# A change to a kernel

A Trainium2 kernel in raw Bass. Each change is traced through the code before it is run; then its result is given, and at the end why.

## The inputs

From the reference program:

~~~python
kernel_name = 'mk_gps_d2_gnn_r8_f8d8bc'
~~~

The reference program's inputs, by name, type and shape:

~~~text
x: float32 [6250, 256]
src: int32 [100000]
dst: int32 [100000]
edge_type_4: int32 [100000]
edge_type_8: int32 [100000]
L0_gnn_weights: float32 [4, 4, 256, 256]
L0_gnn_roots: float32 [4, 256, 256]
L0_gnn_biases: float32 [4, 256]
L0_gnn_ln_gamma: float32 [4, 256]
L0_gnn_ln_beta: float32 [4, 256]
L0_mix_Wqkv: float32 [768, 256]
L0_mix_ln1_g: float32 [256]
L0_mix_ln1_b: float32 [256]
L0_mix_W1: float32 [256, 256]
L0_mix_b1: float32 [256]
L0_mix_W2: float32 [256, 256]
L0_mix_b2: float32 [256]
L0_mix_ln2_g: float32 [256]
L0_mix_ln2_b: float32 [256]
L0_ffn_attention_mask: float32 [8, 1, 1, 512]
L0_ffn_wr: float32 [256, 1]
L0_ffn_br: float32 [1]
L0_ffn_w1: float32 [256, 1024]
L0_ffn_b1: float32 [1024]
L0_ffn_w2: float32 [1024, 256]
L0_ffn_b2: float32 [256]
L1_gnn_weight: float32 [8, 256, 256]
L1_gnn_gamma: float32 [256]
L1_gnn_beta: float32 [256]
L1_mix_wq: float32 [256, 256]
L1_mix_wk: float32 [256, 256]
L1_mix_wv: float32 [256, 256]
L1_mix_wo: float32 [256, 256]
L1_mix_bo: float32 [256]
L1_mix_ln_k_g: float32 [64]
L1_mix_ln_k_b: float32 [64]
L1_mix_ln_v_g: float32 [64]
L1_mix_ln_v_b: float32 [64]
L1_ffn_Wr: float32 [256, 8]
L1_ffn_br: float32 [8]
L1_ffn_W1: float32 [8, 256, 512]
L1_ffn_b1: float32 [8, 512]
L1_ffn_W2: float32 [8, 512, 256]
L1_ffn_b2: float32 [8, 256]
L1_ffn_gamma: float32 [256]
L1_ffn_beta: float32 [256]
~~~

## The kernel

This version passes the check below. Parts that the changes do not touch are left out, as marked.

~~~python
from contextlib import ExitStack
import concourse.bass as bass
from concourse import mybir
ALU = mybir.AluOpType
ACT = mybir.ActivationFunctionType
AX = mybir.AxisListType
F32 = mybir.dt.float32
BF16 = mybir.dt.bfloat16
I32 = mybir.dt.int32
ds = bass.ds
P = 128
N = 6250
D = 256
KH = D // P
E = 100000
NT = -(-N // P)
GT = 7
NG = NT // GT
NP = NT * P
LAST = N - (NT - 1) * P
GR = GT * P
# ... lines 22 to 32 stand in the diff
EP = 125
EC = E // EP
# ... lines 35 to 41 stand in the diff
    def plan(self, banks, rounds):
        base = list(self.used)
# ... lines 44 to 55 left out
def group(resident, g):
    return resident[:, ds(g * (GT * D), GT * D)].rearrange("p (k c) -> p k c", c=D)
def tile_of(resident, g, k, a=0, w=D):
# ... lines 59 to 65 stand in the diff
    eng.reg_load([reg], c.order[0:1, ds(j, 1)])
    return eng.snap(reg, min_val=0, max_val=NT - 1)
def gate(eng, c):
    eng.sem_inc(c.gates[str(eng.engine)], 1)
def transposed(pe, c, src, turn, j0, g, ready=None):
    for h in range(KH):
        for n, (k0, m) in enumerate(CH):
# ... lines 73 to 75 left out
            for k in range(k0, k0 + m):
                last = c.nc.tensor.transpose(c.bank[b][:, (k - k0) * P:(k - k0 + 1) * P], src(k, h), c.ident[:])
            last.then_inc(c.bank_full[b], 1)
def evacuate_transposed(act, c, dst, turn, j0, g, done):
    for h in range(KH):
        for n, (k0, m) in enumerate(CH):
            b, t = turn(j0 + 2 * h + n, g)
            act.wait_ge(c.bank_full[b], t)
            c.nc.scalar.copy(dst[:, h, k0 * P:(k0 + m) * P], c.bank[b][:, 0:m * P]).then_inc(c.bank_free[b], 1)
    act.wait_ge(c.bank_free[b], t + 1)
    act.sem_inc(done, 1)
def stats(dve, c, src, g, s_bn, s_mv):
    for k in range(GT):
        c.nc.vector.bn_stats(c.bn[:, k, :], src(k)).then_inc(s_bn, 1)
# ... lines 90 to 128 left out
        ins = c.nc.vector.tensor_scalar(dst(k), src(k), c.mv[:, k, 0:1], c.rs[:, k:k + 1], ALU.subtract, ALU.mult)
# ... lines 130 to 132 left out
def carver(resident, size=NT * D):
    at = [0]
# ... lines 135 to 146 left out
class Phase:
    def __init__(self, nc, name):
        self.nc, self.name, self.held, self.stack = nc, name, [], ExitStack()
    def sem(self, name):
        self.held.append(self.nc.alloc_semaphore(f"{self.name}_{name}"))
        return self.held[-1]
    def sems(self, names):
        return [self.sem(n) for n in names.split()]
    def sb(self, name, shape, dtype=F32):
        return self.stack.enter_context(self.nc.sbuf_tensor(f"{self.name}_{name}", shape, dtype))
# ... lines 157 to 162 left out
def edge_tables(nc, c, src, dst, et4, et8):
    with Phase(nc, "edges") as ph:
        sb, sem = ph.sb, ph.sem
# ... lines 166 to 170 left out
        cnt = sb("cnt", [P, NT], F32)
        cnt_i = sb("cnt_i", [P, NT], I32)
        nst = sb("nst", [P, NT], F32)
# ... lines 174 to 184 left out
        e0 = sb("e0", [P, SB], F32)
        e0_i = sb("e0_i", [P, SB], I32)
# ... lines 187 to 193 stand in the diff
        valid = c.agg[:, SB * 4 * P:SB * 5 * P].rearrange("p (b s) -> p b s", b=SB)
        row8 = sb("row8", [P, SB * P], I32)
        cut_xn, cut_agg = carver(c.xn[:, SB * 4 * P:], NT * D - SB * 4 * P), carver(c.agg[:, SB * 5 * P:], NT * D - SB * 5 * P)
        of_rel = [cut_xn(EC)[0:EP] for _ in range(REL0)]
        ahead, behind = [cut_agg(EC)[0:EP] for _ in range(REL0)], [cut_agg(EC)[0:EP] for _ in range(REL0)]
        in_first, in_last, own, part, hit = (cut_xn(EC)[0:EP] for _ in range(5))
# ... lines 200 to 202 left out
        upper, lower = sb("upper", [EP, EP], F32), sb("lower", [EP, EP], F32)
        meets = sb("meets", [EP, 4, EP], F32)
        run_counts = sb("run_counts", [EP, 2, REL0], F32)
# ... lines 206 to 213 stand in the diff
        s_ends, s_turned, s_meet, s_extra = (sem(n) for n in ("ends_spread", "ends_turned", "meetings_made", "extras_made"))
        turn = c.ledger.plan([b for b in range(7)] + [7], 1)
        with nc.Block() as block:
            @block.sync
            def _(sp):
                for to, of in ((e_src, src), (e_dst, dst), (e_t4, et4), (e_t8, et8)):
                    sp.dma_start(to[:], of.rearrange("(p n) -> p n", p=EP)).then_inc(s_in, 16)
                sp.wait_ge(s_rec, 4 + 1)
                sp.dma_start(rec_d[0:E, :].rearrange("(p n) f -> p n f", p=EP), e_rec[:]).then_inc(s_recd, 16)
                sp.dma_start(rec_d[E:RECN, :], e_tail[:]).then_inc(s_recd, 16)
                sp.wait_ge(s_ti, 1)
# ... lines 225 to 234 stand in the diff
                nc.gpsimd.iota(step_no[:], [[P, SB]], base=0, channel_multiplier=1,
                               allow_small_or_imprecise_dtypes=True).then_inc(s_iota, 1)
                nc.gpsimd.iota(slot_no[:], [[1, P]], base=0, channel_multiplier=0,
                               allow_small_or_imprecise_dtypes=True).then_inc(s_iota, 1)
                pool.wait_ge(s_recd, 32)
                pool.wait_ge(s_e0, 1)
                for b in range(SB):
                    nc.gpsimd.indirect_dma_start(
                        out=rows[:, b, :], out_offset=None, in_=rec_d,
                        in_offset=bass.IndirectOffsetOnAxis(ap=e0_i[:, b:b + 1], axis=0)).then_inc(s_gat, 16)
            @block.vector
            def _(dve):
                v = nc.vector
                done = [0]
                def then(ins):
                    done[0] += 1
                    ins.then_inc(s_v, 1)
                    dve.wait_ge(s_v, done[0])
# ... lines 253 to 257 left out
                v.tensor_copy(ends_row[:], ends[:].unsqueeze(2).to_broadcast([EP, 2, EP])).then_inc(s_ends, 1)
# ... lines 259 to 271 left out
                v.scalar_tensor_tensor(meets[:, 0, :], first_row, ends[:, 1:2], upper[:], ALU.is_equal, ALU.mult).then_inc(s_meet, 1)
                v.scalar_tensor_tensor(meets[:, 1, :], first_row, ends[:, 0:1], lower[:], ALU.is_equal, ALU.mult).then_inc(s_meet, 1)
                v.scalar_tensor_tensor(meets[:, 2, :], last_row, ends[:, 1:2], upper[:], ALU.is_equal, ALU.mult).then_inc(s_meet, 1)
                v.scalar_tensor_tensor(meets[:, 3, :], last_row, ends[:, 0:1], lower[:], ALU.is_equal, ALU.mult).then_inc(s_meet, 1)
# ... lines 276 to 289 left out
                v.reciprocal(e_rec[:, :, 3].bitcast(F32), own).then_inc(s_rec, 1)
                v.scalar_tensor_tensor(e_rec[:, :, 0], e_t4[:], float(NP), e_src[:], ALU.mult, ALU.add).then_inc(s_rec, 1)
                v.scalar_tensor_tensor(e_rec[:, :, 1], e_t8[:], float(NP), e_src[:], ALU.mult, ALU.add).then_inc(s_rec, 1)
                v.tensor_copy(e_rec[:, :, 2], e_dst[:]).then_inc(s_rec, 1)
                for t in range(1, NT + 1):
                    if t > 1:
                        dve.wait_ge(s_below, t)
                    v.tensor_scalar(hit[:], e_dst[:], float(P * t), 0.0, ALU.is_lt, ALU.add,
                                    accum_out=below[:, t:t + 1]).then_inc(s_below, 1)
# ... lines 299 to 307 stand in the diff
                then(v.scalar_tensor_tensor(key[:], cnt[:], 64.0, no, ALU.mult, ALU.add))
                then(v.tensor_tensor(pairs, over_inner(key[:]), over_outer(key[:]), ALU.is_le))
# ... lines 310 to 313 left out
                then(v.tensor_scalar(over_all[:], rank[:], float(NT), float(1 << 20), ALU.is_equal, ALU.mult))
                then(v.tensor_tensor(incl[:], incl[:], over_all[:], ALU.add))
                then(v.tensor_tensor(pairs, over_inner(rank[:]), over_outer(c.iota[:, 1:NT + 1]), ALU.is_equal))
# ... lines 317 to 323 stand in the diff
                wide = lambda a: a.unsqueeze(1).to_broadcast([P, SB, NT])
                num = step_no[:].unsqueeze(2).to_broadcast([P, SB, NT])
# ... lines 326 to 334 left out
                then(v.tensor_scalar(e0[:], e0[:], float(E), None, ALU.min))
                v.tensor_copy(e0_i[:], e0[:]).then_inc(s_e0, 1)
                then(v.tensor_tensor(left[:], end_f[:], e0[:], ALU.subtract))
# ... lines 338 to 346 stand in the diff
                    for f in (0, 1):
# ... lines 348 to 354 left out
                for b in range(SB):
                    bb, t = turn(1 + b if b < 6 else 7, 0)
                    dve.wait_ge(c.bank_full[bb], t)
                    for f, to in enumerate((c.row4, row8, c.local, c.weight)):
                        ins = v.tensor_copy(to[:, b * P:(b + 1) * P], c.bank[bb][:, f * P:(f + 1) * P])
# ... lines 360 to 365 stand in the diff
                pe.wait_ge(s_ends, 1)
                for n in range(2):
                    ins = nc.tensor.transpose(c.bank[6][0:EP, n * P:n * P + EP], ends_row[:, n, :], c.ident[0:EP, 0:EP])
                ins.then_inc(s_turned, 1)
                pe.wait_ge(s_meet, 4)
                for n in range(2):
                    to = c.bank[7][0:EP, n * REL0:(n + 1) * REL0]
# ... lines 373 to 384 left out
class EdgeSum:
# ... lines 386 to 461 stand in the diff
        for hook in hooks:
            hook(s)
    return after
# ... lines 465 to 469 left out
class Post:
    def __init__(self, nc, c, ph, cut, scratch, vecs, w):
# ... lines 472 to 474 left out
        (self.s_bn, self.s_mv, self.s_root, self.s_u1, self.s_u2, self.s_neg, self.s_exp, self.s_elu, self.s_new, self.s_kept,
         self.s_turned, self.s_xt, self.s_prod, self.s_out, self.s_base) = (ph.sem(f"post_{n}") for n in (
            "partial", "variance", "root_steps", "scaled", "normal", "negative_part", "exp", "elu", "state_made", "state_kept",
            "turned", "xt", "products", "evicted", "base_made"))
        self.s_store = [ph.sem(f"post_stored{j}") for j in range(2)]
    def vector(self, dve, n, t, cols, last=False):
        v, c = self.nc.vector, self.c
# ... lines 482 to 488 stand in the diff
                gate(dve, c)
# ... lines 490 to 512 left out
            if s == 14 and not last:
                dve.wait_ge(self.s_prod, n * 3 - 2)
                v.tensor_tensor(agg, c.bank[1][:, 0:D], self.vecs[:, 2, :], ALU.add).then_inc(self.s_base, 1)
        return after
    def exponential(self, act, n):
        act.wait_ge(self.s_u2, n)
        gate(act, self.c)
        self.nc.scalar.activation(self.ex, self.u, ACT.Relu, scale=-1.0).then_inc(self.s_neg, 1)
        act.wait_ge(self.s_neg, n)
        gate(act, self.c)
        self.nc.scalar.activation(self.ex, self.ex, ACT.Exp, scale=-1.0).then_inc(self.s_exp, 1)
    def tensor(self, pe, n):
        c, t = self.c, self.nc.tensor
        def after(s):
            if s == 11:
                pe.wait_ge(self.s_new, n)
                pe.wait_ge(self.s_out, n * 2)
                gate(pe, c)
                for h in range(KH):
                    ins = t.transpose(c.bank[3][:, h * P:(h + 1) * P], self.xs[:, h * P:(h + 1) * P], c.ident[:])
                ins.then_inc(self.s_turned, 1)
            if s == 12:
                pe.wait_ge(self.s_xt, n)
                pe.wait_ge(self.s_base, n)
                for h in range(KH):
                    ins = t.matmul(c.bank[1][:, 0:D], self.xt[:, h, :], self.w[:, h, REL0 * D:], start=(h == 0), stop=(h == KH - 1))
                ins.then_inc(self.s_prod, 1)
            if s in (13, 14, 15, 16):
                j, h = (s - 13) // KH, (s - 13) % KH
                if s == 15:
                    pe.wait_ge(self.s_base, n + 1)
                ins = t.matmul(c.bank[3 - 2 * j][:], self.xt[:, h, :], self.w[:, h, j * 512:(j + 1) * 512],
                               start=(h == 0), stop=(h == KH - 1))
                if h == KH - 1:
                    ins.then_inc(self.s_prod, 1)
# ... lines 548 to 555 left out
    def way_out(self, act, n, j):
        act.wait_ge(self.s_store[j], n * 16)
        act.wait_ge(self.s_prod, n * 3 + (j - 1))
        self.nc.scalar.copy(self.outs[:, j, :], self.c.bank[3 - 2 * j][:]).then_inc(self.s_out, 1)
# ... lines 560 to 565 left out
class Keys0:
    cols = 1
# ... lines 568 to 570 left out
        self.wt, self.xt, self.er, self.rr, self.v1 = cut(KH, 2 * D), cut(KH, P), cut(D), cut(D), cut(KH, P + 4)
# ... lines 572 to 586 left out
    def sums(self, start, stop):
        return self.nc.tensor.matmul(self.c.bank[2][:, 0:KH * (P + 1)], self.c.ones[:], self.zero, start=start, stop=stop)
# ... lines 589 to 612 left out
    def tensor(self, pe, i, first, second):
        c, t = self.c, self.nc.tensor
        def after(s):
            if s == 3 and first:
                pe.wait_ge(self.s_xt, i * 16 + 16)
                pe.wait_ge(self.s_act, i * 3 + 1)
                gate(pe, c)
                for h in range(KH):
                    ins = t.matmul(c.bank[0][:], self.xt[:, h, :], self.wt[:, h, :], start=(h == 0), stop=(h == KH - 1))
                ins.then_inc(self.s_mm, 1)
            if s == 10 and first:
                pe.wait_ge(self.s_k, i + 1)
                pe.wait_ge(self.s_real, i + 1)
                for h in range(KH):
                    ins = t.matmul(c.bank[2][:, h * (P + 1):(h + 1) * (P + 1)], self.er[:, h * P:(h + 1) * P],
                                   self.v1[:, h, 0:P + 1], start=False, stop=False)
                ins.then_inc(self.s_sum, 1)
# ... lines 630 to 638 left out
    def vector(self, dve, i, first, second):
        v, c = self.nc.vector, self.c
        def after(s):
            if s == 6 and first:
                dve.wait_ge(self.s_act, i * 3 + 4)
                v.scalar_tensor_tensor(self.er, self.er, 1.0, self.rr, ALU.min, ALU.add).then_inc(self.s_k, 1)
                gate(dve, c)
                v.tensor_copy(self.v1[:, :, P:P + 1], c.real[:, ds(i, 1)].unsqueeze(1).to_broadcast([P, KH, 1]))\
                    .then_inc(self.s_real, 1)
        return after
class RowsBehind:
    cols = 2
# ... lines 651 to 680 left out
        self.nc.scalar.activation(self.u, self.u, ACT.Identity, bias=self.shift[:, 0:1], scale=self.rs[:, 0:1])\
# ... lines 682 to 692 left out
class Attend(RowsBehind):
# ... lines 694 to 699 left out
        self.s_x, self.s_q, self.s_den, self.s_rec = (ph.sem(f"attend_{n}") for n in ("loaded", "queries", "denominators", "reciprocals"))
# ... lines 701 to 729 left out
    def tensor(self, pe, i, first, second):
        c, t = self.c, self.nc.tensor
        def after(s):
            if s == 3 and first:
                pe.wait_ge(self.s_xt, i * 16 + 16)
                pe.wait_ge(self.s_act, i * 2 + 1)
                gate(pe, c)
                self.by_columns(self.wq)
            if s == 10 and first:
                pe.wait_ge(self.s_q, i + 1)
                pe.wait_ge(self.s_u, i + 1)
                for h in range(KH):
                    ins = t.matmul(c.bank[2][:, h * (P + 4):(h + 1) * (P + 4)], self.et[:, h, :], self.kv[:, h, :],
                                   start=True, stop=True)
                ins.then_inc(self.s_mm2, 1)
# ... lines 745 to 755 left out
    def vector(self, dve, i, first, second):
        v, c = self.nc.vector, self.c
        def after(s):
# ... lines 759 to 770 left out
            if s == 12 and first:
                both = c.bank[2][:, 0:KH * (P + 4)].rearrange("p (s m) -> p s m", s=KH)
# ... lines 773 to 789 left out
class Feed(RowsBehind):
# ... lines 791 to 828 left out
    def tensor(self, pe, i, first, second):
        c, t = self.c, self.nc.tensor
        def after(s):
            if s == 2 and first:
                pe.wait_ge(self.s_dma, i * 16 + 16)
                pe.wait_ge(self.s_act, i * 2 + 1)
                gate(pe, c)
                self.turn(pe, self.x, c.bank[0])
            if s == 5 and first:
                pe.wait_ge(self.s_xt, i + 1)
                self.by_columns(self.w1)
            if s == 9 and first:
                pe.wait_ge(self.s_act, i * 2 + 3)
                pe.wait_ge(self.s_u, i + 1)
                for h in range(KH):
                    ins = t.matmul(c.bank[2][:, 0:D], self.ht[:, h, :], self.w2[:, h, :], start=(h == 0), stop=(h == KH - 1))
                ins.then_inc(self.s_mm2, 1)
# ... lines 846 to 860 left out
    def vector(self, dve, i, first, second):
        v, c = self.nc.vector, self.c
        def after(s):
# ... lines 864 to 887 left out
def gnn0(nc, c, a):
    W, roots = a["L0_gnn_weights"], a["L0_gnn_roots"]
    with Phase(nc, "gnn0") as ph:
        sb = ph.sb
        msg = sb("msg", [P, SLOTS, D], F32)
# ... lines 893 to 898 stand in the diff
        outs = flat_msg[:, 0:6 * 2 * D].rearrange("p (o n) -> p o n", o=6)
# ... lines 900 to 906 stand in the diff
        s_store = [ph.sem(f"tables_stored{o}") for o in range(6)]
# ... lines 908 to 914 left out
        LASTL = DEPTH - 1
        with nc.Block() as block:
            @block.sync
            def _(sp):
# ... lines 919 to 923 left out
                def vectors(l, bias):
                    for j, (n, at) in enumerate((("L0_gnn_ln_gamma", l), ("L0_gnn_ln_beta", l), ("L0_gnn_biases", bias))):
                        sp.dma_start(vecs[:, j, :], a[n][at:at + 1, :].to_broadcast([P, D])).then_inc(s_vec, 16)
# ... lines 927 to 930 left out
                with sp.Fori(0, NG) as g:
                    for k in range(GT):
                        at = g * GR + k * P
# ... lines 934 to 1030 left out
            def _(act):
# ... lines 1032 to 1035 left out
                def prepare(n, g):
# ... lines 1037 to 1039 left out
                    nc.scalar.copy(stage[:, 0:m * D], c.xn[:, ds(g * (GT * D) + k0 * D, m * D)]).then_inc(s_stage, 1)
# ... lines 1041 to 1046 left out
                def way_out(n, g):
                    k0, m = CH[n]
                    for k in range(k0, k0 + m):
                        for j in range(2):
                            b, t = turn(3 * k + j, g)
                            o = ways[2 * k + j]
                            act.wait_ge(s_store[o], stored(2 * k + j, g))
                            act.wait_ge(c.bank_full[b], t)
                            nc.scalar.copy(outs[:, o, :], c.bank[b][:]).then_inc(s_out, 1)
                            act.wait_ge(s_out, g * (2 * GT) + (2 * k + j + 1))
                            act.sem_inc(c.bank_free[b], 1)
                act.sem_inc(post.s_kept, 1)
                act.sem_inc(post.s_out, 2)
# ... lines 1060 to 1065 left out
                prepare(1, NG - 1)
                way_out(0, NG - 1)
# ... lines 1068 to 1093 stand in the diff
                    pool.wait_ge(s_store[o], NG * per[o] * 16 + 16)
                for l in range(DEPTH):
                    if l:
                        for j in range(2):
                            pool.wait_ge(post.s_store[j], l * NT * 16 + 16)
# ... lines 1099 to 1102 left out
            def _(dve):
                dve.wait_ge(s_vec, 48)
                with dve.Fori(0, NG) as g:
                    for k in range(GT):
                        b, t = turn(3 * k + 2, g)
                        dve.wait_ge(c.bank_full[b], t)
                        nc.vector.tensor_tensor(tile_of(c.agg, g, k), c.bank[b][:, 0:D], vecs[:, 2, :], ALU.add).then_inc(s_root, 1)
                        dve.wait_ge(s_root, g * GT + (k + 1))
                        dve.sem_inc(c.bank_free[b], 1)
                dve.sem_inc(post.s_base, 1)
# ... lines 1113 to 1117 left out
                for l, work in enumerate(behind):
                    work.begin_vector(dve)
                    dve.wait_ge(post.s_base, l * NT + 1)
                    gate(dve, c)
                    edges.vector(dve, l * NT, work.vector(dve, 0, True, False))
# ... lines 1123 to 1129 stand in the diff
                dve.wait_ge(post.s_base, LASTL * NT + 1)
                gate(dve, c)
# ... lines 1132 to 1138 stand in the diff
def spread(dram_vec, n=D):
    return dram_vec.rearrange("(a n) -> a n", a=1).to_broadcast([P, n])
def weights0(nc, c, a, wt):
    nat = c.agg[:, 0:10 * D].rearrange("p (b i) -> p b i", i=D)
    with Phase(nc, "weights0") as ph:
        s_in, = ph.sems("natural_in")
# ... lines 1145 to 1168 left out
def norm0(nc, c, wt):
    with Phase(nc, "norm0") as ph:
        s_bn, s_mv, s_rs, s_tmp, s_nrm, s_out = ph.sems("partial variance rstd sum normal weights_parked")
        with nc.Block() as block:
            @block.sync
            def _(sp):
                sp.dma_start(c.wt_d, wt[:]).then_inc(s_out, 16)
                sp.wait_ge(s_out, 16)
            @block.gpsimd
            def _(pool):
                with pool.Fori(0, NG) as g:
                    rstd(pool, c, g, s_mv, s_rs, s_tmp)
            @block.vector
            def _(dve):
                with dve.Fori(0, NG) as g:
                    stats(dve, c, lambda k: tile_of(c.res, g, k), g, s_bn, s_mv)
                    normalise(dve, c, lambda k: tile_of(c.xn, g, k), lambda k: tile_of(c.res, g, k), g, s_rs, s_nrm)
# ... lines 1186 to 1239 left out
        s_in, s_x1, s_bn, s_mv, s_rs, s_tmp, s_nrm, s_sc, s_scb, s_base, s_yb, s_y = ph.sems(
            "weights_in sum_made partial variance rstd sum normal score score_biased base_made y_biased y_scaled")
# ... lines 1242 to 1301 left out
def select(nc, c, score, take):
    ROUNDS = 64
    with Phase(nc, "select") as ph:
        lo, hi, mid, cnt, up, dn, top = (ph.sb(n, [P, 1]) for n in ("lo", "hi", "mid", "cnt", "up", "dn", "top"))
        junk, above, equal, off, off2, lim = (ph.sb(n, [P, NT]) for n in ("junk", "above", "equal", "off", "off2", "lim"))
        before = ph.sb("before", [P, P])
# ... lines 1308 to 1329 left out
                def then(ins):
                    done[0] += 1
                    ins.then_inc(s_v, 1)
                    dve.wait_ge(s_v, done[0])
# ... lines 1334 to 1378 left out
        s_in, = ph.sems("natural_in")
# ... lines 1380 to 1403 left out
def tables1(nc, c, a, take):
    W = a["L1_gnn_weight"]
    with Phase(nc, "tables1") as ph:
# ... lines 1407 to 1409 left out
        s_in, s_xt, s_half, s_half2, s_xtu, s_copy, s_x2, s_bn, s_mv, s_rs, s_tmp, s_nrm, s_msk = ph.sems(
            "weights_in xt halves_made other_halves_made xt_used copied x_made partial variance rstd sum normal masked")
# ... lines 1412 to 1414 left out
        with nc.Block() as block:
            @block.sync
            def _(sp):
# ... lines 1418 to 1423 left out
                with sp.Fori(0, NG) as g:
                    for k in range(GT):
                        at = ds(g * GR + k * P, P)
# ... lines 1427 to 1480 left out
            def _(dve):
                v = nc.vector
                def norm(g):
# ... lines 1484 to 1493 left out
                    last = stage[:, GT - 1, :]
# ... lines 1495 to 1507 left out
class Keys1:
    HD, NH = 64, 8
    def __init__(self, nc, c, ph, wt):
        self.nc, self.c, self.wt = nc, c, wt
# ... lines 1512 to 1520 left out
    def scalar(self, act, i, first, second):
        if first:
            self.stage(act, i)
        if second:
            act.wait_ge(self.s_sum, i)
            act.wait_ge(self.s_rs, i)
            for n in range(self.NH):
                self.nc.scalar.activation(self.hat[:, n, :], self.c.bank[1][:, n * self.HD:(n + 1) * self.HD], ACT.Identity,
                                          bias=self.shift[:, n:n + 1], scale=self.rs[:, n:n + 1]).then_inc(self.s_hat, 1)
# ... lines 1530 to 1560 left out
    def sums(self, pe, i):
        t, c = self.nc.tensor, self.c
        flat = self.hat[:].rearrange("p i e -> p (i e)")
        pe.wait_ge(self.s_hat, (i + 1) * self.NH + 1)
        for s in range(KH):
            vs = flat[:, D + s * P:D + (s + 1) * P]
            t.matmul(c.bank[2][:, s * P:(s + 1) * P], vs, flat[:, s * P:(s + 1) * P], start=False, stop=False)
            t.matmul(c.bank[2][:, D + s:D + s + 1], vs, c.ones[:, 0:1], start=False, stop=False)
        t.matmul(c.bank[3][:, 0:D], c.ones[:], flat[:, 0:D], start=False, stop=False).then_inc(self.s_sum, 1)
    def tensor(self, pe, i, first, second):
        def after(s):
            if s == 1 and first:
                self.turn(pe, i)
            if s == 8 and second:
                self.sums(pe, i - 1)
            if s == 10 and first:
                self.keys(pe, i)
# ... lines 1578 to 1582 left out
    def vector(self, dve, i, first, second):
        v, c, NH = self.nc.vector, self.c, self.NH
        kv = c.bank[1][:].rearrange("p (i e) -> p i e", i=NH)
        def after(s):
            if s == 13 and first:
                dve.wait_ge(self.s_kv, i + 2)
                for n in range(NH):
                    v.bn_stats(self.bn[:, n, :], kv[:, n, :]).then_inc(self.s_bn, 1)
                dve.wait_ge(self.s_bn, (i + 1) * NH)
                gate(dve, c)
                for n in range(NH):
                    v.bn_aggr(self.mv[:, n, :], self.bn[:, n, :]).then_inc(self.s_mv, 1)
                dve.wait_ge(self.s_mv, (i + 1) * NH)
                inverse_root(dve, c, self.rs[:], self.ve[:], self.tmp[:], self.mv[:, :, 1], self.s_pow, i)
                v.scalar_tensor_tensor(self.shift[:], self.mv[:, :, 0], -1.0, self.rs[:], ALU.mult, ALU.mult)\
                    .then_inc(self.s_rs, 1)
# ... lines 1599 to 1607 stand in the diff
        with nc.Block() as block:
            @block.sync
            def _(sp):
                sp.dma_start(c.row4[:], c.row8_d).then_inc(s_in, 16)
            @block.tensor
            def _(pe):
                keys.begin_tensor(pe)
                for i in range(NT):
                    edges.tensor(pe, i + n0, keys.tensor(pe, i, True, i > 0))
                drain(keys.tensor(pe, NT, False, True))
# ... lines 1618 to 1625 stand in the diff
                gate(pool, c)
# ... lines 1627 to 1629 left out
            def _(dve):
                keys.begin_vector(dve)
                nc.vector.memset(c.agg[:], 0.0).then_inc(s_agg, 1)
# ... lines 1633 to 1647 left out
        s_in, s_v, s_m = ph.sems("weights_in vector_steps factors_made")
# ... lines 1649 to 1663 left out
                def then(ins):
                    done[0] += 1
                    ins.then_inc(s_v, 1)
                    dve.wait_ge(s_v, done[0])
# ... lines 1668 to 1704 left out
def batch_norm(nc, c, a, scale):
    with Phase(nc, "batch") as ph:
        sq = ph.sb("sq", [P, GT, D])
        acc, mean, gam, eps, power = (ph.sb(n, [P, D]) for n in ("acc", "mean", "gam", "eps", "power"))
        s_in, s_acc, s_v, s_cen, s_msk, s_sq, s_squ, s_p, s_mean = ph.sems(
            "gamma_in accumulated vector_steps centred masked squares squares_used pool_steps mean_made")
        turn = c.ledger.plan([0], NG)
        turn2 = c.ledger.plan([1], NG)
        with nc.Block() as block:
# ... lines 1714 to 1743 left out
            def _(dve):
# ... lines 1745 to 1762 left out
                with dve.Fori(0, NG) as g:
# ... lines 1764 to 1766 left out
                    last = tile_of(c.agg, g, GT - 1)
# ... lines 1768 to 1780 left out
def mix1_main(nc, c, a, scale, mx, total):
    with Phase(nc, "mix1") as ph:
        stage, nrm = ph.sb("stage", [P, GT, D]), ph.sb("norm", [P, GT, D])
        xt = ph.sb("xt", [P, KH, GR])
        bias, bo = ph.sb("bias", [P, 1, D]), ph.sb("bo", [P, 1, D])
# ... lines 1786 to 1884 left out
        s_in, s_v, s_e, s_w, s_bc = ph.sems("weights_in vector_steps differences_made shares_made exponentials")
# ... lines 1886 to 1909 left out
                def then(ins):
                    done[0] += 1
                    ins.then_inc(s_v, 1)
                    dve.wait_ge(s_v, done[0])
# ... lines 1914 to 1952 left out
def experts(nc, c, a, chosen, share, out):
    with Phase(nc, "experts") as ph:
# ... lines 1955 to 1957 left out
        u = ph.sb("rows", [P, GT, D])
# ... lines 1959 to 1962 left out
        (s_in, s_w, s_stage, s_u, s_y, s_bn, s_mv, s_rs, s_tmp, s_nrm, s_gam, s_bet, s_out, s_store) = ph.sems(
            "weights_in weighted staged rows_biased rows_summed partial variance rstd sum normal gamma beta rows_done stored")
        with nc.Block() as block:
            @block.sync
            def _(sp):
# ... lines 1968 to 1987 left out
                at = (NG - 1) * GR
# ... lines 1989 to 2021 left out
            def _(dve):
# ... lines 2023 to 2032 left out
                with dve.Fori(0, NG) as g:
# ... lines 2034 to 2044 left out
                    v.tensor_tensor(u[:], u[:], vec[:, 1:2, :].to_broadcast([P, GT, D]), ALU.add).then_inc(s_bet, 1)
# ... lines 2046 to 2051 left out
def program(nc, a, out):
# ... lines 2053 to 2055 left out
    with ctx:
        sb = lambda n, s, d: ctx.enter_context(nc.sbuf_tensor(n, s, d))
        c.sem = lambda n: ctx.enter_context(nc.semaphore(n))
        c.ledger = Ledger()
        c.bank = [ctx.enter_context(nc.psum_tensor(f"bank{b}", [P, 512], F32)) for b in range(8)]
        c.bank_full = [c.sem(f"bank_full{b}") for b in range(8)]
# ... lines 2062 to 2068 stand in the diff
        c.agg = sb("sums", [P, NT * D], F32)
        c.ident = sb("ident", [P, P], F32)
        c.ones = sb("ones", [P, P], F32)
        c.iota = sb("iota", [P, P], F32)
# ... lines 2073 to 2077 left out
        c.rs = sb("rs", [P, GT], F32)
        c.row_no = sb("row_no", [P, 1], F32)
# ... lines 2080 to 2086 stand in the diff
        c.tl_d = nc.dram_tensor("step_tiles", (SB * P,), I32, kind="Internal").ap()
        c.row8_d = nc.dram_tensor("table_rows_1", (P, SB * P), I32, kind="Internal").ap()
# ... lines 2089 to 2092 left out
        c.xt_d = nc.dram_tensor("first_norm_columns", (NT, P, KH * P), F32, kind="Internal").ap()
        c.x_d = nc.dram_tensor("first_rows", (NP, D), F32, kind="Internal").ap()
# ... lines 2095 to 2105 stand in the diff
            mx, scale, total = small("mx", [P, KH, D]), small("scale", [P, D]), small("total", [P, D])
            chosen, share = small("chosen", [1, 2], I32), small("share", [P, 2])
            ffn0(nc, c, a, score)
            select(nc, c, score, take)
            with nc.sbuf_tensor("acc1", [P, 4 * P + KH], F32) as acc:
                with nc.sbuf_tensor("wt1", [P, KH, 2 * D], F32) as wt:
# ... lines 2112 to 2114 left out
                with nc.sbuf_tensor("nat1", [P, 2, D], F32) as nat, nc.sbuf_tensor("wo1", [P, KH, D], F32) as wo:
# ... lines 2116 to 2121 left out
def constants(nc, c, x):
    s_x, s_pad, s_c, s_v, s_free = (c.sem(n) for n in ("x_in", "pad_cleared", "constants_made", "ident_cleared", "real_step"))
# ... lines 2124 to 2170 left out
~~~

## The check

Each version is built for the chip and then run in the instruction-level simulator with its race detector on. The run must end, and the outputs must be finite and agree with the reference within bounds. A version can fail by a data race, a semaphore race, a deadlock, NaN or inf, wrong values, a read of memory that it has not written, or a refusal by the build. The simulator fills memory that was never written with NaN and refuses most reads of bytes that still belong to an earlier tile.

## Change 1, to the kernel above

~~~diff
--- before.py
+++ after.py
@@ -22,11 +22,10 @@
 CH = ((0, 4), (4, 3))
 DEPTH, REL0, REL1 = 4, 4, 8
 EPS = 1e-5
-JOIN = 1
 SLOTS = 17
-SUMS = SLOTS // JOIN
-PARTS = ((0, 6), (6, 6), (12, 5))
-TILES_AT = SUMS - 6
+SCALAR_SLOTS = ((1, 3, 5, 7), (9, 11, 13, 15))
+VECTOR_SLOTS = tuple(s for s in range(SLOTS) if not any(s in part for part in SCALAR_SLOTS))
+TILES_AT = 11
 STEPS = NT * SLOTS
 SUM_SLOTS = 4
 SB = -(-STEPS // P)
@@ -35,7 +34,7 @@
 RECN = E + P
 KK = N // 2 - 1
 BIG = 1.0e30
-assert (E + NT * (JOIN * P - 1)) // P <= STEPS and NG * GT == NT and EP * EC == E
+assert (E + NT * (P - 1)) // P <= STEPS and NG * GT == NT and EP * EC == E
 class Ledger:
     def __init__(self):
         self.used = [0] * 8
@@ -59,7 +58,7 @@
     return resident[:, ds(g * (GT * D) + (k * D + a), w)]
 def body_tiles(eng, c, n):
     regs = c.regs[n % 2]
-    eng.reg_load(regs, c.body_row[0:1, ds(n % NT * (SUMS + 1), SUMS + 1)])
+    eng.reg_load(regs, c.body_row[0:1, ds(n % NT * (SLOTS + 1), SLOTS + 1)])
     return [eng.snap(r, min_val=0, max_val=NT - 1) for r in regs]
 def ranked_tile(eng, c, j):
     reg = c.rank_reg[str(eng.engine)]
@@ -187,7 +186,6 @@
         left = sb("left", [P, SB], F32)
         low = sb("low", [P, SB], F32)
         tile_i = sb("tile_i", [P, SB], I32)
-        step_row = sb("step_row", [1, STEPS], I32)
         rows = c.xn[:, 0:SB * 4 * P].bitcast(I32).rearrange("p (b n) -> p b n", b=SB)
         slot_no = sb("slot_no", [P, P], F32)
         plane = c.agg[:, 0:SB * 4 * P].rearrange("p (b f s) -> p b f s", b=SB, f=4)
@@ -206,8 +204,8 @@
         extra = sb("extra", [EP, 2, REL0], F32)
         two_runs = sb("two_runs", [EP, 1], F32)
         rec_d = c.rec_d
-        s_in, s_rec, s_recd, s_gat, s_tl, s_row, s_tr = (sem(n) for n in (
-            "edges_in", "records_made", "records_stored", "records_gathered", "step_tiles_stored", "step_tiles_loaded", "rows_stored"))
+        s_in, s_rec, s_recd, s_gat, s_tl, s_tr = (sem(n) for n in (
+            "edges_in", "records_made", "records_stored", "records_gathered", "step_tiles_stored", "tile_row_loaded"))
         s_below, s_v, s_pl, s_iota, s_e0, s_ti, s_meta = (sem(n) for n in (
             "below_counted", "edge_vector_steps", "planes_made", "iotas_made", "step_starts_made",
             "step_tiles_made", "planes_copied"))
@@ -225,10 +223,11 @@
                 sp.dma_start(c.tl_d.rearrange("(b p) -> p b", p=P), tile_i[:],
                              allow_slow_non_contiguous=True).then_inc(s_tl, 16)
                 sp.wait_ge(s_tl, 16)
-                sp.dma_start(step_row[:], c.tl_d[0:STEPS].rearrange("(a s) -> a s", a=1)).then_inc(s_row, 16)
+                sp.dma_start(c.body_row[:].rearrange("p (i n) -> p i n", n=SLOTS + 1)[:, :, 0:SLOTS],
+                             c.tl_d[0:STEPS].rearrange("(a i n) -> a i n", a=1, n=SLOTS)).then_inc(s_tr, 16)
                 sp.wait_ge(s_meta, 4 * SB)
                 sp.dma_start(c.row8_d, row8[:]).then_inc(s_tr, 16)
-                sp.wait_ge(s_tr, 16)
+                sp.wait_ge(s_tr, 32)
             @block.gpsimd
             def _(pool):
                 nc.gpsimd.memset(e_tail[:], 0).then_inc(s_rec, 1)
@@ -299,9 +298,9 @@
                 dve.wait_ge(c.bank_full[0], 1)
                 then(v.tensor_copy(start[:], c.bank[0][:, 0:NT + 1]))
                 then(v.tensor_tensor(cnt[:], start[:, 1:NT + 1], start[:, 0:NT], ALU.subtract))
-                then(v.tensor_scalar(cnt_i[:], cnt[:], float(JOIN * P - 1), None, ALU.add))
-                then(v.tensor_scalar(cnt_i[:], cnt_i[:], (JOIN * P).bit_length() - 1, None, ALU.arith_shift_right))
-                then(v.tensor_scalar(nst[:], cnt_i[:], float(JOIN), None, ALU.mult))
+                then(v.tensor_scalar(cnt_i[:], cnt[:], float(P - 1), None, ALU.add))
+                then(v.tensor_scalar(cnt_i[:], cnt_i[:], 7, None, ALU.arith_shift_right))
+                then(v.tensor_copy(nst[:], cnt_i[:]))
                 over_inner = lambda a: a.unsqueeze(1).to_broadcast([P, NT, NT])
                 over_outer = lambda a: a.unsqueeze(2).to_broadcast([P, NT, NT])
                 no = c.iota[:, 0:NT]
@@ -317,7 +316,7 @@
                 then(v.tensor_tensor(pairs2, pairs, over_inner(no), ALU.mult))
                 then(v.tensor_reduce(key[:], pairs2, AX.X, ALU.add))
                 then(v.tensor_copy(c.order[:], key[0:1, :]))
-                ends_of = c.body_row[:].rearrange("p (i n) -> p i n", n=SUMS + 1)[:, :, SUMS]
+                ends_of = c.body_row[:].rearrange("p (i n) -> p i n", n=SLOTS + 1)[:, :, SLOTS]
                 then(v.tensor_copy(ends_of[:, 0:1], key[0:1, 0:1]))
                 then(v.tensor_copy(ends_of[:, 1:NT], key[0:1, 0:NT - 1]))
                 dve.wait_ge(s_iota, 2)
@@ -338,9 +337,6 @@
                 then(v.tensor_scalar(low[:], tile_f[:], float(P), -1.0, ALU.mult, ALU.add))
                 for b in range(SB):
                     then(v.tensor_scalar(valid[:, b, :], slot_no[:], left[:, b:b + 1], None, ALU.is_lt))
-                dve.wait_ge(s_row, 16)
-                then(v.tensor_copy(c.body_row[:].rearrange("p (i n) -> p i n", n=SUMS + 1)[:, :, 0:SUMS],
-                                   step_row[:].rearrange("p (i n j) -> p i n j", n=SUMS, j=JOIN)[:, :, :, 0]))
                 dve.wait_ge(s_gat, 16 * SB)
                 recs = rows[:].rearrange("p b (s f) -> p b s f", f=4)
                 for b in range(SB):
@@ -360,6 +356,8 @@
                         ins.then_inc(s_meta, 1)
                     dve.wait_ge(s_meta, 4 * (b + 1))
                     dve.sem_inc(c.bank_free[bb], 1)
+                then(v.tensor_scalar(c.less[:].rearrange("p (i k) -> p i k", i=NT),
+                                     c.weight[:, 0:STEPS].rearrange("p (i s) -> p i s", i=NT)[:, :, 1:SLOTS:2], -1.0, None, ALU.mult))
                 dve.sem_inc(c.bank_free[0], 1)
             @block.tensor
             def _(pe):
@@ -386,76 +384,76 @@
     def __init__(self, nc, c):
         self.nc, self.c = nc, c
         self.landed = [c.sem(f"message{s}_landed") for s in range(SLOTS)]
-        self.hot_begun, self.hot_ready, self.summed, self.added = (
-            c.sem(n) for n in ("hot_begun", "hot_made", "steps_summed", "steps_added"))
+        self.hot_ready, self.away_ready, self.act_hot_ready, self.summed, self.added = (
+            c.sem(n) for n in ("hot_made", "distances_made", "scalar_hot_made", "steps_summed", "steps_added"))
         self.tiles = None
-    def use(self, msg, hot, rows, weighted):
-        self.msg, self.hot, self.rows, self.weighted = msg, hot, rows, weighted
-    def sums(self, n, p):
-        return self.c.bank[4 + (n * SUMS + p) % SUM_SLOTS][:, 0:D]
+    def use(self, msg, hot, away, rows, weighted):
+        self.msg, self.hot, self.away, self.rows, self.weighted = msg, hot, away, rows, weighted
+    def sums(self, n, s):
+        return self.c.bank[4 + (n * SLOTS + s) % SUM_SLOTS][:, 0:D]
     def gpsimd(self, pool, n, table):
         for s in range(SLOTS):
-            if n and s % JOIN == 0:
-                pool.wait_ge(self.summed, (n - 1) * SUMS + s // JOIN + 1)
+            if n:
+                pool.wait_ge(self.summed, (n - 1) * SLOTS + s + 1)
             at = n % NT * SLOTS + s
             self.nc.gpsimd.indirect_dma_start(
                 out=self.msg[:, s, :], out_offset=None, in_=table,
                 in_offset=bass.IndirectOffsetOnAxis(ap=self.rows[:, at:at + 1], axis=0)).then_inc(self.landed[s], 16)
-    def begin_hots(self, dve, n, k):
-        s0, w = PARTS[k]
-        at = n % NT * SLOTS + s0
+    def one_hot(self, n, s):
+        at, c = n % NT * SLOTS + s, self.c
+        to, local, weight = self.hot[:, s, :], c.local[:, at:at + 1], c.weight[:, at:at + 1]
+        if self.weighted:
+            ins = self.nc.vector.tensor_scalar(to, c.iota[:], local, weight, ALU.is_equal, ALU.mult)
+        else:
+            ins = self.nc.vector.tensor_scalar(to, c.iota[:], local, None, ALU.is_equal)
+        ins.then_inc(self.hot_ready, 1)
+    def scalar_hots(self, act, n, h):
+        c, slots, made = self.c, SCALAR_SLOTS[h], (2 * n + h) * len(SCALAR_SLOTS[0])
         if n:
-            dve.wait_ge(self.summed, (n - 1) * SUMS + -(-(s0 + w) // JOIN))
-        self.nc.vector.tensor_tensor(self.hot[:, s0:s0 + w, :], self.c.iota[:].unsqueeze(1).to_broadcast([P, w, P]),
-                                     self.c.local[:, at:at + w].unsqueeze(2).to_broadcast([P, w, P]), ALU.is_equal)\
-            .then_inc(self.hot_begun if self.weighted else self.hot_ready, 1)
-    def end_hots(self, dve, n, k):
-        if not self.weighted:
-            return
-        s0, w = PARTS[k]
-        at = n % NT * SLOTS + s0
-        to = self.hot[:, s0:s0 + w, :]
-        dve.wait_ge(self.hot_begun, n * len(PARTS) + k + 1)
-        self.nc.vector.tensor_tensor(to, to, self.c.weight[:, at:at + w].unsqueeze(2).to_broadcast([P, w, P]), ALU.mult)\
-            .then_inc(self.hot_ready, 1)
+            act.wait_ge(self.summed, (n - 1) * SLOTS + slots[-1] + 1)
+        if made:
+            act.wait_ge(self.act_hot_ready, made)
+        for k, s in enumerate(slots):
+            at = n % NT * SLOTS + s
+            self.nc.scalar.activation(self.away[:, k, :], c.iota[:], ACT.Abs, bias=c.local[:, at:at + 1], scale=-1.0)\
+                .then_inc(self.away_ready, 1)
+        act.wait_ge(self.away_ready, made + len(slots))
+        for k, s in enumerate(slots):
+            at, odd = n % NT * SLOTS + s, n % NT * (SLOTS // 2) + s // 2
+            if self.weighted:
+                bias, scale = c.weight[:, at:at + 1], c.less[:, odd:odd + 1]
+            else:
+                bias, scale = c.ones[:, 0:1], -1.0
+            self.nc.scalar.activation(self.hot[:, s, :], self.away[:, k, :], ACT.Relu, bias=bias, scale=scale)\
+                .then_inc(self.act_hot_ready, 1)
     def begin_vector(self, dve, n):
-        for k in range(len(PARTS)):
-            self.begin_hots(dve, n, k)
-            self.end_hots(dve, n, k)
+        for s in VECTOR_SLOTS:
+            self.one_hot(n, s)
         self.tiles = body_tiles(dve, self.c, n)
     def vector(self, dve, n, after, last=False):
         tiles = self.tiles
-        for p in range(SUMS):
-            dve.wait_ge(self.summed, n * SUMS + p + 1)
-            if n or p:
-                dve.wait_ge(self.added, n * SUMS + p)
-            at = self.c.agg[:, ds(tiles[p] * D, D)]
-            self.nc.vector.tensor_tensor(at, at, self.sums(n, p), ALU.add).then_inc(self.added, 1)
-            if not last:
-                for k, (s0, w) in enumerate(PARTS):
-                    if (s0 + w - 1) // JOIN == p:
-                        self.begin_hots(dve, n + 1, k)
-            for s in range(p * JOIN, (p + 1) * JOIN):
-                after(s)
-            if not last:
-                if p == TILES_AT:
-                    self.tiles = body_tiles(dve, self.c, n + 1)
-                for k, (s0, w) in enumerate(PARTS):
-                    if (s0 + w - 1) // JOIN == p:
-                        self.end_hots(dve, n + 1, k)
+        for s in range(SLOTS):
+            dve.wait_ge(self.summed, n * SLOTS + s + 1)
+            if n or s:
+                dve.wait_ge(self.added, n * SLOTS + s)
+            at = self.c.agg[:, ds(tiles[s] * D, D)]
+            self.nc.vector.tensor_tensor(at, at, self.sums(n, s), ALU.add).then_inc(self.added, 1)
+            if s in VECTOR_SLOTS and not last:
+                self.one_hot(n + 1, s)
+            after(s)
+            if s == TILES_AT and not last:
+                self.tiles = body_tiles(dve, self.c, n + 1)
     def tensor(self, pe, n, after):
         for s in range(SLOTS):
-            p = s // JOIN
-            for k, (s0, w) in enumerate(PARTS):
-                if s == s0:
-                    pe.wait_ge(self.hot_ready, n * len(PARTS) + k + 1)
-            if s % JOIN == 0 and n * SUMS + p >= SUM_SLOTS:
-                pe.wait_ge(self.added, n * SUMS + p - SUM_SLOTS + 1)
+            if s in VECTOR_SLOTS:
+                pe.wait_ge(self.hot_ready, n * len(VECTOR_SLOTS) + VECTOR_SLOTS.index(s) + 1)
+            else:
+                made = [u for part in SCALAR_SLOTS for u in part]
+                pe.wait_ge(self.act_hot_ready, n * len(made) + made.index(s) + 1)
+            if n * SLOTS + s >= SUM_SLOTS:
+                pe.wait_ge(self.added, n * SLOTS + s - SUM_SLOTS + 1)
             pe.wait_ge(self.landed[s], n * 16 + 16)
-            ins = self.nc.tensor.matmul(self.sums(n, p), self.hot[:, s, :], self.msg[:, s, :],
-                                        start=(s % JOIN == 0), stop=(s % JOIN == JOIN - 1))
-            if s % JOIN == JOIN - 1:
-                ins.then_inc(self.summed, 1)
+            self.nc.tensor.matmul(self.sums(n, s), self.hot[:, s, :], self.msg[:, s, :], start=True, stop=True).then_inc(self.summed, 1)
             after(s)
 def both(*hooks):
     def after(s):
@@ -482,7 +480,7 @@
         agg, state = c.agg[:, ds(t * D, D)], c.xn[:, ds(t * D, D)]
         def after(s):
             if s == 0:
-                dve.wait_ge(c.edges.added, n * SUMS)
+                dve.wait_ge(c.edges.added, n * SLOTS)
                 gate(dve, c)
                 v.bn_stats(self.bn, agg).then_inc(self.s_bn, 1)
                 dve.wait_ge(self.s_bn, n)
@@ -893,6 +891,7 @@
         hot = sb("hot0", [P, SLOTS, P], F32)
         w = sb("w0", [P, KH, (REL0 + 1) * D], F32)
         vecs = sb("vecs", [P, 3, D], F32)
+        away = sb("away", [P, len(SCALAR_SLOTS[0]), P], F32)
         own = sb("own", [P, 2 * D + 16], F32)
         xt = hot[:].rearrange("p s e -> p (s e)")[:, 0:KH * GR].rearrange("p (h r) -> p h r", h=KH)
         flat_msg = msg[:].rearrange("p s d -> p (s d)")
@@ -900,7 +899,7 @@
         stage = flat_msg[:, 6 * 2 * D:]
         scratch = carver(c.res)
         edges = c.edges = EdgeSum(nc, c)
-        edges.use(msg, hot, c.row4, True)
+        edges.use(msg, hot, away, c.row4, True)
         post = Post(nc, c, ph, cutter(own), scratch, vecs, w)
         s_w, s_xt, s_out, s_root, s_stage, s_tabs, s_vec, s_keep, s_res, s_turned0, s_turned1 = ph.sems(
             "weights_in xt_ready tile_made roots_made staged layer_tables vectors_in first_rows_kept residual_in columns_kept columns_kept_too")
@@ -1068,26 +1067,37 @@
                 way_out(1, NG - 1)
                 for kept in s_turned:
                     act.wait_ge(kept, NG * 32 + 32)
+                for h in range(2):
+                    edges.scalar_hots(act, 0, h)
                 act.wait_ge(s_keep, 32)
                 for l, work in enumerate(behind):
                     work.begin_scalar(act)
                     work.scalar(act, 0, True, False)
+                    for h in range(2):
+                        edges.scalar_hots(act, l * NT + 1, h)
                     for i in range(1, NT):
                         n = i + l * NT
                         t = ranked_tile(act, c, i - 1)
                         work.scalar(act, i, True, True)
                         post.exponential(act, n)
+                        edges.scalar_hots(act, n + 1, 0)
                         post.turned(act, n, t)
-                        for j in range(2):
-                            post.way_out(act, n, j)
+                        post.way_out(act, n, 0)
+                        edges.scalar_hots(act, n + 1, 1)
+                        post.way_out(act, n, 1)
                     t = ranked_tile(act, c, NT - 1)
                     post.exponential(act, (l + 1) * NT)
                     work.scalar(act, NT, False, True)
                     post.turned(act, (l + 1) * NT, t)
                     for j in range(2):
                         post.way_out(act, (l + 1) * NT, j)
+                for h in range(2):
+                    edges.scalar_hots(act, LASTL * NT + 1, h)
                 for n in range(LASTL * NT + 1, DEPTH * NT + 1):
                     post.exponential(act, n)
+                    for h in range(2):
+                        if n + 1 < DEPTH * NT:
+                            edges.scalar_hots(act, n + 1, h)
             @block.gpsimd
             def _(pool):
                 for o in range(6):
@@ -1123,7 +1133,7 @@
                     dve.wait_ge(s_vec, l * 48 + 96)
                     for i in range(1, NT):
                         n = i + l * NT
-                        edges.vector(dve, n, both(post.vector(dve, n, edges.tiles[SUMS], work.cols), work.vector(dve, i, True, True)))
+                        edges.vector(dve, n, both(post.vector(dve, n, edges.tiles[SLOTS], work.cols), work.vector(dve, i, True, True)))
                     t = ranked_tile(dve, c, NT - 1)
                     drain(both(post.vector(dve, (l + 1) * NT, t, work.cols), work.vector(dve, NT, False, True)))
                     work.end_vector(dve)
@@ -1132,7 +1142,7 @@
                 edges.vector(dve, LASTL * NT, nothing)
                 dve.wait_ge(s_vec, LASTL * 48 + 96)
                 for n in range(LASTL * NT + 1, DEPTH * NT):
-                    edges.vector(dve, n, post.vector(dve, n, edges.tiles[SUMS], 1, last=True), last=(n == DEPTH * NT - 1))
+                    edges.vector(dve, n, post.vector(dve, n, edges.tiles[SLOTS], 1, last=True), last=(n == DEPTH * NT - 1))
                 t = ranked_tile(dve, c, NT - 1)
                 drain(post.vector(dve, DEPTH * NT, t, 1, last=True))
                 dve.wait_ge(post.s_new, DEPTH * NT)
@@ -1599,9 +1609,9 @@
         return after
 def gnn1(nc, c, wt, acc):
     with Phase(nc, "gnn1") as ph:
-        msg, hot = ph.sb("msg", [P, SLOTS, D]), ph.sb("hot", [P, SLOTS, P])
+        msg, hot, away = ph.sb("msg", [P, SLOTS, D]), ph.sb("hot", [P, SLOTS, P]), ph.sb("away", [P, len(SCALAR_SLOTS[0]), P])
         edges = c.edges
-        edges.use(msg, hot, c.row4, False)
+        edges.use(msg, hot, away, c.row4, False)
         keys = Keys1(nc, c, ph, wt)
         s_in, s_agg, s_acc = ph.sems("rows_in sums_cleared sums_read")
         n0 = DEPTH * NT
@@ -1618,8 +1628,13 @@
                 keys.end_tensor(pe)
             @block.scalar
             def _(act):
+                for h in range(2):
+                    edges.scalar_hots(act, n0, h)
                 for i in range(NT + 1):
                     keys.scalar(act, i, i < NT, i > 0)
+                    for h in range(2):
+                        if i + 1 < NT:
+                            edges.scalar_hots(act, n0 + i + 1, h)
             @block.gpsimd
             def _(pool):
                 pool.wait_ge(s_in, 16)
@@ -2062,7 +2077,7 @@
         c.bank_free = [c.sem(f"bank_free{b}") for b in range(8)]
         c.gates = {str(e.engine): c.sem(f"waits_passed_{n}") for n, e in
                    (("pe", nc.tensor), ("act", nc.scalar), ("dve", nc.vector), ("pool", nc.gpsimd), ("sp", nc.sync))}
-        c.regs = [[nc.vector.alloc_register(f"tile{n}_{u}") for u in range(SUMS + 1)] for n in range(2)]
+        c.regs = [[nc.vector.alloc_register(f"tile{n}_{u}") for u in range(SLOTS + 1)] for n in range(2)]
         c.rank_reg = {str(e.engine): e.alloc_register("ranked") for e in (nc.vector, nc.scalar, nc.sync)}
         c.res = sb("residual", [P, NT * D], F32)
         c.xn = sb("state", [P, NT * D], F32)
@@ -2080,7 +2095,7 @@
         c.real = sb("real", [P, NT], F32)
         c.meta = sb("meta", [P, SB * P, 2], F32)
         c.local, c.weight = c.meta[:, :, 0], c.meta[:, :, 1]
-        c.body_row = sb("body_row", [1, NT * (SUMS + 1)], I32)
+        c.body_row = sb("body_row", [1, NT * (SLOTS + 1)], I32)
         c.row4 = sb("row4", [P, SB * P], I32)
         c.order = sb("order", [1, NT], I32)
         c.rec_d = nc.dram_tensor("edge_records", (RECN, 4), I32, kind="Internal").ap()
@@ -2095,11 +2110,13 @@
         c.tabs = [nc.dram_tensor(f"tables0_{n}", (REL0 * NP, D), F32, kind="Internal").ap() for n in range(2)]
         c.tab1_d = nc.dram_tensor("tables1", (REL1 * NP, D), F32, kind="Internal").ap()
         constants(nc, c, a["x"])
-        edge_tables(nc, c, a["src"], a["dst"], a["edge_type_4"], a["edge_type_8"])
-        with nc.sbuf_tensor("wt", [P, KH, 5 * D], F32) as wt:
-            weights0(nc, c, a, wt)
-            norm0(nc, c, wt)
-        gnn0(nc, c, a)
+        with nc.sbuf_tensor("less", [P, NT * (SLOTS // 2)], F32) as less:
+            c.less = less
+            edge_tables(nc, c, a["src"], a["dst"], a["edge_type_4"], a["edge_type_8"])
+            with nc.sbuf_tensor("wt", [P, KH, 5 * D], F32) as wt:
+                weights0(nc, c, a, wt)
+                norm0(nc, c, wt)
+            gnn0(nc, c, a)
         with ExitStack() as l1:
             small = lambda n, s, d=F32: l1.enter_context(nc.sbuf_tensor(n, s, d))
             score, take = small("score", [P, NT]), small("take", [P, NT])
~~~

### Trace

1. The hunks in order.
 - Constants: `JOIN`, `SUMS` and `PARTS` go. `SCALAR_SLOTS` is two parts of four odd slots, `VECTOR_SLOTS` is the nine even slots, and `TILES_AT = 11`.
 - `body_tiles` uses `SLOTS + 1`, still 18.
 - `edge_tables`: `step_row` and `s_row` go. A DMA fills `c.body_row` from `tl_d`, raising `s_tr`, and the final wait becomes 32. DVE writes the new `c.less`.
 - `EdgeSum`: even hots are built on DVE one at a time, odd hots on ACT through `away`. New semaphores are `away_ready` and `act_hot_ready`.
 - `gnn0`: `away` is allocated and `scalar_hots` calls enter the ACT stream.
 - `gnn1`: the same, unweighted.
 - `program`: `less` [P, 392] lives through `gnn0`.

2. Constants. NT = 49 and STEPS = 49*17 = 833, so SB = 7. The old `SUMS - 6` is 11, so `TILES_AT` keeps its value. With JOIN = 1 the shift is `(128).bit_length() - 1` = 7, and the multiply by 1.0 becomes a copy. Step counts are unchanged.

3. `body_row`. The destination `[:, :, 0:SLOTS]` is [1, 49, 17], and the source `(a i n)` is [1, 49, 17] over 833 elements. Can it collide with DVE's `ends_of` column 17? The bytes differ. DVE also writes `ends_of` through `then`, which waits for completion, before the step tiles, and sp passes `s_ti` before the stores. The source is in DRAM after `sp.wait_ge(s_tl, 16)`. Both DMAs raise `s_tr`, and the only wait is `sp.wait_ge(s_tr, 32)`, the full total of both, so the shared-semaphore warning in the Trainium skill's DMA page does not bite. The removed `s_row` wait had only the removed copy behind it.

4. `less`. Source view: `c.weight[:, 0:833]` as (49, 17), slots `1:17:2`, eight of them. The output is (49, 8). Its last input was written before `dve.wait_ge(s_meta, 4 * (b + 1))` with b = 6. `then` waits for the write and the block ends before `gnn0`. The largest `odd` is 48*8 + 7 = 391, inside 392. In `gnn1` the tensor is gone, but `weighted` is False and only `c.ones` is read.

5. Arithmetic. `away` = |local - iota|. The weighted hot is Relu(w - w*away): w at distance 0, exactly 0 at distance 1, negative and clipped further off. The weight is a reciprocal, or 0 from the cleared tail, so it is not negative. The unweighted form is Relu(1 - away). Local values are whole numbers, so no fraction survives. The operands are SBUF fp32 with [P, 1] bias and scale, a form the kernel already uses in `scale=self.rs[:, 0:1]`. The Trainium skill's ScalarE page says cheap functions such as abs and relu are in every table set.

6. `away` reuse. For n = 0, h = 0: four Abs, wait `away_ready` 4, four Relu. For h = 1, made = 4: `act.wait_ge(self.act_hot_ready, made)` closes the overwrite, then `away_ready` 8. For n = 195, h = 1: made = 391*4 = 1564, equal to all earlier Relus.

7. Coverage of n. `scalar_hots` runs for n = 0. For l = 0..2 it runs for l*49 + 1 and then, with i = 1..48, for l*49 + 2 to (l+1)*49. That reaches 147. Then 148, then n + 1 = 149..195. `gnn1` makes 196 and then 197..244. Each n appears once and in order. PE waits `n * 8 + made.index(s) + 1`: slot 15 of n = 244 needs 1960 = 245*8. Even slots need `n * 9 + index + 1`, 2205 at the end, matched by nine `one_hot` calls per n.

8. Hot overwrite. On DVE, `one_hot(n + 1, s)` follows the wait for `n * SLOTS + s + 1`. On ACT, part 0 waits for slot 7 of step n - 1 and part 1 for slot 15. Matmuls complete in order, so the earlier slots are covered. `begin_vector` lost its wait; in `gnn1` the buffer is new in a new block.

9. Can ACT's new waits close a cycle? Middle trip n = 60. After `exponential`, part 0 of 61 waits for slot 7 of 60. PE hooks up to slot 7 need from ACT at most `work.scalar(i)`, issued earlier. Then `post.turned` serves PE at s = 12. `way_out` 0 needs the s = 14 product. Part 1 needs slot 15 of 60, whose matmul precedes the s = 15 hook, and nothing before that slot needs `way_out` 1. `s_base` comes from DVE at s = 14. Last steps: `exponential(n)` waits on DVE work in step n, whose hots were made one turn earlier. In `gnn1`, PE's s = 8 and s = 10 hooks use `keys.scalar(i)`, issued before `scalar_hots(n0 + i + 1)`. No cycle appears.

10. The first use in `gnn0`: `xt = hot[...][:, 0:KH * GR]` covers 1792 of 2176 columns, slots 0 to 13. Does ACT write slots 1..13 while something reads `xt`? The column stores, if those are `s_turned`, are ended by `act.wait_ge(kept, NG * 32 + 32)`. For PE, ACT's last `way_out` passes bank_full of `turn(3 * k + j)` with k = 6, j = 1, that is turn 19. The roots product is turn 20, evicted by DVE. It reads `xt` for k = 6, columns 768..895 (slot 6) and 1664..1791 (slot 13). Slot 13 belongs to ACT's part 1. If PE issues turn 20 last and no hidden wait covers it, no printed line orders that read before the Relu of slot 13.

11. Correction to step 10: the PE order, the issuers of `s_turned` and one line between the two last `way_out` calls are left out, so the hazard is not established. In time, ACT has a bank copy, the stores' completion, eight Abs and several Relus before slot 13, against one short product. It stays the chief doubt.

12. Space in `gnn0`, in bytes per partition. Three residents 150528, `msg` 17408, `hot` 8704, `w` 10240, `vecs` 3072, `away` 2048, `own` 2112, `meta` 7168, `body_row` 3528, `row4` 3584, three [P, P] 1536, `less` 1568: 211496. The limit is about 208 KiB, about 212,800, leaving about 1,300. `real` and `order` take 392, leaving about 900 for small tensors such as `bn`, `mv` and `rs`, some on left-out lines. It is tight, but seems to fit. `edge_tables` shrinks, since `step_row` took 3332 and `less` takes 1568.

13. Weighing. Counts, order and arithmetic close. Two doubts remain: slot 13 against the last roots product, a possible data race, and the small space margin. The riskiest new access is ACT's first write into `hot` over `xt`, guarded in print by the last `way_out` and `act.wait_ge(kept, NG * 32 + 32)`. The forecast is a pass, with a data race as the likeliest failure.

Verdict before the run: it passes the check (chance of passing: 66 in 100).

### Result

The version failed with a data race.

~~~text
RaceCondition: Single-core race (core 0)
WRITE(gnn0_hot0) without proper synchronization with prior op READ(gnn0_hot0) which is PE instruction #447, but this WRITE is only synchronized with PE instructions through #445.
Prior Instruction I-4492 :  PE Matmult out=[dt.float32@bank2_set:[[512, 128], [1, 256]]] in=[dt.float32@gnn0_w0_set+2304:[[2560, 128], [1, 256]], dt.float32@gnn0_hot0_set+1664:[[2176, 128], [1, 128]]] start_tensor_calc=False stop_tensor_calc=True tile_size=(128, 128) tile_position=(0, 0)  update:S[bank_full2]++1
Current Instruction I-21904 : ACT Activation out=[dt.float32@gnn0_hot0_set+1664:[[2176, 128], [1, 128]]] in=[dt.float32@gnn0_away_set+256:[[512, 128], [1, 128]], dt.float32@meta_set+27:[[1792, 128], [2, 1]], dt.float32@less_set+6:[[392, 128], [1, 1]], 0] func=ActivationFunctionType.Relu  update:S[scalar_hot_made]++1
~~~

## Trying a fix

Step 10 found it: PE #447, the second matmul of turn 20, reads `xt` from column 1664, slot 13. ACT's Relu I-21904 writes there, ordered only through #445, turn 19's last matmul. The added `edges.scalar_hots(act, 0, h)` needs turn 20's `bank_full` on ACT.

~~~diff
--- before.py
+++ after.py
@@ -1068,4 +1068,6 @@
                 for kept in s_turned:
                     act.wait_ge(kept, NG * 32 + 32)
+                b, t = turn(3 * (GT - 1) + 2, NG - 1)
+                act.wait_ge(c.bank_full[b], t)
                 for h in range(2):
                     edges.scalar_hots(act, 0, h)
~~~

The wait takes bank and count from the same plan that DVE uses, for k = GT - 1 in the last group, so ACT's first hots follow matmul #447. PE raises that count without needing these hots, hence no cycle. Later increments come from PE in order, so they do not race with the wait. No space is added. What remains is a second fault hidden later, in the ACT and PE interplay or in `gnn1`. Chance of passing: 84 in 100.

The patched version passed the check.

The run confirms that ACT's wait on `c.bank_full[b]` for `turn(3 * (GT - 1) + 2, NG - 1)` supplies the missing order, and the patched version ends without a deadlock; it was not run on a chip. That PE raises this count without needing the new hots rested on left-out PE lines. It is a cure: only the overlap of ACT's first hots with the last root product goes, and the change stays whole.

## Why change 1 failed

A write must be ordered by a semaphore after an earlier read of the same bytes on another engine. The message applies that rule, and the Trainium skill's architecture page calls unsynchronised concurrent access a real hazard. Before the change DVE built every hot, behind its own `bank_full` waits. A chip could corrupt the last tile's roots.

The trace in hindsight. Step 10 named the exact pair, and step 11 let it go: "In time, ACT has a bank copy, the stores' completion, eight Abs and several Relus before slot 13, against one short product". Elapsed time is not an order, and the checker looks for a semaphore chain.

Step 11 also assumed that an unprinted line might supply one. It counted a left-out line between the two last `way_out` calls, which is false: the left-out lines end at 1065, `way_out(0, NG - 1)` is line 1067, and the hunk starts at line 1068 with `way_out(1, NG - 1)`. The printed code already argued against such an order: `way_out` stops at j = 1, the only printed wait for `turn(3 * k + 2, g)` is DVE's, and ACT goes from `way_out(1, NG - 1)` through the `s_turned` waits directly to `scalar_hots`.

Step 13 then called ACT's first writes into `hot` guarded by those lines, which is false for slot 13: they cover the other products and the kept columns. The space doubt of step 12 did not come true, since both the failing and the patched version were built and ran.

To carry over. When work that fills a reused buffer moves to another engine, list every last reader and writer of each alias of that buffer and find the new engine's own semaphore path to each. A wait that the old engine held does not move with the work, and a long delay does not replace it.
